# A change to a kernel

A Trainium2 kernel in raw Bass. Each change is traced through the code before it is run; then its result is given, and at the end why.

## The inputs

From the reference program:

~~~python
kernel_name = 'mk_conv_attn_hybrid_d4_conv_nhwc768_r4_3de461'
~~~

The reference program's inputs, by name, type and shape:

~~~text
x: float32 [4, 48, 48, 192]
L0_conv_rope_cos: float32 [2304, 12]
L0_conv_rope_sin: float32 [2304, 12]
L0_conv_Wq: float32 [96, 192]
L0_conv_Wk: float32 [96, 192]
L0_conv_Wv: float32 [96, 192]
L0_conv_q_bias: float32 [96]
L0_conv_v_bias: float32 [96]
L0_conv_Wp: float32 [192, 96]
L0_conv_bp: float32 [192]
L1_conv_w1: complex64 [4, 48, 48]
L1_conv_b1: complex64 [4, 48]
L1_conv_w2: complex64 [4, 48, 48]
L1_conv_b2: complex64 [4, 48]
L1_conv_Wb: float32 [192, 192]
L1_conv_bb: float32 [192]
L2_attn_Wq: float32 [192, 192]
L2_attn_bq: float32 [192]
L2_attn_Wk: float32 [192, 192]
L2_attn_bk: float32 [192]
L2_attn_Wv: float32 [192, 192]
L2_attn_bv: float32 [192]
L2_attn_Wc: float32 [192, 192]
L2_attn_bc: float32 [192]
L2_ffn_switch_w: float32 [192, 8]
L2_ffn_switch_b: float32 [8]
L2_ffn_w1: float32 [8, 192, 768]
L2_ffn_b1: float32 [8, 768]
L2_ffn_w2: float32 [8, 768, 192]
L2_ffn_b2: float32 [8, 192]
L3_attn_Wq: float32 [192, 192]
L3_attn_bq: float32 [192]
L3_attn_Wk: float32 [192, 192]
L3_attn_bk: float32 [192]
L3_attn_Wv: float32 [192, 192]
L3_attn_bv: float32 [192]
L3_ffn_weight: float32 [192, 192]
~~~

## The kernel

This version passes the check below. Parts that the changes do not touch are left out, as marked.

~~~python
import concourse.bass as bass
from concourse import mybir
from contextlib import ExitStack
F32, BF16, I32 = mybir.dt.float32, mybir.dt.bfloat16, mybir.dt.int32
ALU = mybir.AluOpType
ACT = mybir.ActivationFunctionType
X = mybir.AxisListType.X
P = 128
def allocators(nc, ctx, stage):
    ctx.enter_context(nc.cleanup_on_exit())
    def sb(name, shape, dtype):
        return ctx.enter_context(nc.sbuf_tensor(f"{stage}_{name}", shape, dtype))
    def ps(name, shape, dtype):
        return ctx.enter_context(nc.psum_tensor(f"{stage}_{name}", shape, dtype))
    def sem(name):
        return nc.alloc_semaphore(f"{stage}_{name}")
    return sb, ps, sem
class GroupNorm:
    def __init__(self, nc, sb, ps, sem, images, N, C, group_mean, identity):
        self.nc, self.images, self.N, self.HC = nc, images, N, C // 2
        self.TILES = N // P
        self.CHUNKS = 6
        self.W = N // self.CHUNKS
        self.TPC = self.TILES // self.CHUNKS
# ... lines 25 to 36 left out
        self.tr_full, self.tr_free = sem("tr_full"), sem("tr_free")
        self.moments_ready, self.group_ready = sem("moments_ready"), sem("group_ready")
        self.var_ready, self.std_ready, self.normed = sem("var_ready"), sem("std_ready"), sem("normed")
# ... lines 40 to 46 left out
    def each_image(self, eng, body):
        with eng.Fori(0, self.images // 2 - 1) as pair:
            for i in range(2):
                for c in range(self.CHUNKS):
                    body(pair * 2 + i, i, c, 2)
        for i in range(2):
            for c in range(self.CHUNKS):
                body(self.images - 2 + i, i, c, 1 - i)
    def load(self, sp, b, i, image, first=False):
# ... lines 56 to 117 left out
    def normalise(self, dve, i, c):
        for half in range(2):
            part = self.xn[i][0:self.HC, half, c * self.W:(c + 1) * self.W]
# ... lines 121 to 123 left out
def rope_projections(nc, x, w_qkv, rotation, cos, sin, group_mean, ident, q_parts, k_parts, v_rows, heads, eps):
    images, N, C = x.shape
    HC = C // 2
    D = cos.shape[0]
    d = D // heads
    with ExitStack() as ctx:
        sb, ps, sem = allocators(nc, ctx, "rope")
# ... lines 131 to 136 left out
        CH, W, TPC = gn.CHUNKS, gn.W, gn.TPC
# ... lines 138 to 145 left out
        consts_in = sem("consts_in")
# ... lines 147 to 297 left out
def softmax_heads(nc, q_parts, k_parts, q_runs, k_runs, v_rows, ident, m_rows, out_rows, N, d, scale):
# ... lines 299 to 302 left out
    TILES = N // P
# ... lines 304 to 307 left out
    GROUP = 4
    PIECES = 3
    PT = TILES // PIECES
    CHUNKS = [(c, min(512, N - c)) for c in range(0, N, 512)]
# ... lines 312 to 316 left out
    DEEP = 3
    LONG = 10
    with ExitStack() as ctx:
        sb, ps, sem = allocators(nc, ctx, "softmax")
# ... lines 321 to 337 left out
        ident_in = sem("ident_in")
# ... lines 339 to 347 left out
        copied, stored, ones_set = sem("copied"), sem("stored"), sem("ones_set")
# ... lines 349 to 440 left out
        def _(pe):
            def max_chunk(h, i, m, first=False):
# ... lines 443 to 448 left out
                for g in range(4):
                    rows = j * P + 32 * g
# ... lines 451 to 573 left out
def attention_output(nc, x, head_rows, w_out, expand, y, heads, d):
    images, N, C = x.shape
    D = heads * d
    CH = 6
    W = N // CH
    TPC = W // P
# ... lines 580 to 582 left out
    with ExitStack() as ctx:
        sb, ps, sem = allocators(nc, ctx, "attn_out")
        w = sb("w_out", [D + 1, C], F32)
        copy_rows = sb("copy_rows", [heads * S, S, D], F32)
        rows = [sb(f"rows{i}", [D + 1, N], F32) for i in range(2)]
# ... lines 588 to 592 left out
        consts_in, ones_row = sem("consts_in"), sem("ones_row")
        rows_in = [sem(f"rows_in{i}") for i in range(2)]
        inverted, spread, scaled = sem("inverted"), sem("spread"), sem("scaled")
        x_in, projected, added, stored = [sem(f"x_in{i}") for i in range(2)], sem("projected"), sem("added"), [sem(f"stored{i}") for i in range(2)]
        block = ctx.enter_context(nc.Block())
        ROWS_DMAS = heads + 1
        def tokens(of, b, c):
            return of[b, c * W:(c + 1) * W, :].rearrange("(t p) c -> p t c", p=P)
        def each_image(eng, body):
            with eng.Fori(0, images // 2 - 1) as pair:
                for i in range(2):
                    body(pair * 2 + i, i, True)
            for i in range(2):
                body(images - 2 + i, i, i == 0)
# ... lines 607 to 655 left out
        def _(dve):
# ... lines 657 to 659 left out
            def add(b, c):
# ... lines 661 to 665 left out
            def image(b, i, following):
                for c in range(CH):
                    dve.wait_ge(spread, b * CH + c + 1)
                    part = rows[i][0:D, c * W:(c + 1) * W]
# ... lines 670 to 685 left out
def fourier_front(nc, x, w_bias, group_mean, ident, row_dft, y, spectrum, eps):
    images, N, C = x.shape
    HC = C // 2
    TWO, OUT = row_dft.shape
    with ExitStack() as ctx:
        sb, ps, sem = allocators(nc, ctx, "fft_front")
# ... lines 692 to 696 left out
        CH, W, TPC = gn.CHUNKS, gn.W, gn.TPC
# ... lines 698 to 705 left out
        consts_in = sem("consts_in")
        biased, added = sem("biased"), sem("added")
        stored, spectrum_out = ([sem(f"{n}{i}") for i in range(2)] for n in ("stored", "spectrum_out"))
# ... lines 709 to 822 left out
def fourier_mix(nc, spectrum, column_dft, mix, mix_bias, column_inverse, ident, mixed):
    images, H, _, KW, C = spectrum.shape
# ... lines 825 to 829 left out
    with ExitStack() as ctx:
        sb, ps, sem = allocators(nc, ctx, "fft_mix")
# ... lines 832 to 840 left out
        consts_in, columns_in = sem("consts_in"), sem("columns_in")
        full, free, stored, negated = sem("full"), sem("free"), sem("stored"), sem("negated")
# ... lines 843 to 945 left out
def fourier_back(nc, mixed, row_inverse, x, y):
    images, N, C = x.shape
    OUT, TWO = row_inverse.shape
    TILES = N // TWO
    PAIRS = TILES // 2
    PER = 4
    DEEP = 3
    with ExitStack() as ctx:
        sb, ps, sem = allocators(nc, ctx, "fft_back")
        w = sb("row_inverse", [OUT, TWO], F32)
        rows = [sb(f"rows{i}", [OUT, PER, C], F32) for i in range(DEEP)]
# ... lines 957 to 959 left out
        consts_in = sem("consts_in")
        loaded, stored = ([sem(f"{n}{i}") for i in range(DEEP)] for n in ("loaded", "stored"))
        full, added = sem("full"), sem("added")
        block = ctx.enter_context(nc.Block())
        CH = TILES // PER
# ... lines 965 to 1007 left out
    def __init__(self, nc, sb, ps, sem, N, C, identity, turned=None):
        self.nc, self.N, self.C, self.HC = nc, N, C, C // 2
        self.TILES = N // P
        self.CHUNKS = 6
        self.W = N // self.CHUNKS
        self.TPC = self.TILES // self.CHUNKS
# ... lines 1014 to 1020 left out
        self.x_loaded, self.tr_full, self.tr_free = sem("x_loaded"), sem("tr_full"), sem("tr_free")
        self.var_ready, self.std_ready, self.normed = sem("var_ready"), sem("std_ready"), sem("normed")
# ... lines 1023 to 1026 left out
    def load(self, sp, b, image, first=False):
# ... lines 1028 to 1067 left out
def wide_attention(nc, x, w_qk, w_v, w_out, out_bias, ident, y, eps, scale):
    images, N, C = x.shape
    HC = C // 2
    TILES = N // P
    ROWS = N // C
    CHUNKS = [(c, min(512, N - c)) for c in range(0, N, 512)]
    TGROUPS = [(t, min(4, TILES - t)) for t in range(0, TILES, 4)]
    with ExitStack() as ctx:
        sb, ps, sem = allocators(nc, ctx, "wide")
# ... lines 1077 to 1090 left out
        consts_in, res_in, res_biased, stored = sem("consts_in"), sem("res_in"), sem("res_biased"), sem("stored")
# ... lines 1092 to 1103 left out
        OVER = C - P
# ... lines 1105 to 1138 left out
        def _(pe):
# ... lines 1140 to 1160 left out
            def short_parts(i):
                for c, (at, width) in enumerate(CHUNKS):
                    rows = slice(c % 2 * OVER, c % 2 * OVER + OVER)
# ... lines 1164 to 1192 left out
            pe.wait_ge(consts_in, 112)
# ... lines 1194 to 1251 left out
        def _(dve):
# ... lines 1253 to 1270 left out
            def image(b, with_next):
# ... lines 1272 to 1283 left out
                for m in range(TILES // 3):
                    for f in range(2):
                        n = 2 * m + f
                        dve.wait_ge(out_full, b * OUTS + n + 1)
                        rows = residual[:, f, 2 * m:2 * m + 2, :].rearrange("p j c -> p (j c)")
                        nc.vector.tensor_tensor(rows, bank(n)[0:HC, 0:2 * C], rows, ALU.add).then_inc(out_added, 1)
# ... lines 1290 to 1295 left out
class TokenNorm:
    def __init__(self, nc, sb, ps, sem, rows, tiles, C, identity):
        self.nc, self.R, self.T, self.HC, self.identity = nc, rows, tiles, C // 2, identity
        self.W = rows * tiles
# ... lines 1300 to 1302 left out
        self.normal = [sb(f"normal{i}", [rows, tiles, C], F32) for i in range(2)]
        self.xn = [sb(f"xn{i}", [self.HC + 1, 2, self.W], F32) for i in range(2)]
        self.turned = [ps(f"turned{i}", [P, 512], F32) for i in range(2)]
        self.var_ready, self.std_ready, self.normed = sem("var_ready"), sem("std_ready"), sem("normed")
        self.tr_full, self.tr_free, self.ones_row = sem("tr_full"), sem("tr_free"), sem("ones_row")
# ... lines 1308 to 1311 left out
    def find_moments(self, dve, i, x, eps):
# ... lines 1313 to 1319 left out
        nc.vector.tensor_scalar(self.var[i][:, :], self.moments[i][:, :, 1], eps, None, ALU.add).then_inc(self.var_ready, 1)
# ... lines 1321 to 1323 left out
    def normalise(self, dve, k, i, x, first=False):
        nc = self.nc
        dve.wait_ge(self.std_ready, k + 1)
        if not first:
            dve.wait_ge(self.tr_full, 2 * (k - 1))
# ... lines 1329 to 1333 left out
        last.then_inc(self.normed, 1)
    def transposes(self, pe, k, i, first=False):
        pe.wait_ge(self.normed, k + 1)
        for half in range(2):
# ... lines 1338 to 1343 left out
            last.then_inc(self.tr_full, 1)
    def copies(self, act, k, i, read, read_count):
        if read is not None:
            act.wait_ge(read, read_count)
        for half in range(2):
            act.wait_ge(self.tr_full, 2 * k + half + 1)
            self.nc.scalar.copy(self.xn[i][0:self.HC, half, :], self.turned[half][0:self.HC, 0:self.W]).then_inc(self.tr_free, 1)
def retention_projections(nc, x, rows, slots, top_probs, y, w_qk, w_v, ident, q_parts, k_parts, k_rows, v_rows, heads, eps):
    images, N, C = x.shape
    HC = C // 2
    d = C // heads
    CH = 6
    TPC = N // P // CH
    W = TPC * P
    CHUNKS = images * CH
    VH = CH // 2
    with ExitStack() as ctx:
        sb, ps, sem = allocators(nc, ctx, "ret_proj")
        identity = sb("identity", [P, P], F32)
        wqk, wv = sb("wqk", [HC + 1, 2, 2, 2, HC], F32), sb("wv", [HC + 1, 2, C], F32)
        slot, prob = sb("slot", [P, CHUNKS * TPC], I32), sb("prob", [P, CHUNKS * TPC], F32)
        found = [sb(f"found{i}", [P, TPC, C], F32) for i in range(3)]
        tokens = [sb(f"tokens{i}", [P, TPC, C], F32) for i in range(3)]
        norm = TokenNorm(nc, sb, ps, sem, P, TPC, C, identity)
# ... lines 1368 to 1373 left out
        consts_in, lists_in, padded = sem("consts_in"), sem("lists_in"), sem("padded")
        tokens_in, gathered, tokens_out = ([sem(f"{n}{i}") for i in range(3)] for n in ("tokens_in", "gathered", "tokens_out"))
# ... lines 1376 to 1382 left out
        def chunk_of(flat, k):
            return flat[bass.ds(k * W, W), :].rearrange("(t p) c -> p t c", p=P)
        def each_image(eng, body):
            with eng.Fori(0, images - 1) as b:
                for c in range(CH):
                    body(b, c, 3)
            for c in range(CH):
                body(images - 1, c, CH - 1 - c)
        @block.sync
        def _(sp):
            def load(k, i, first=False):
                if not first:
                    sp.wait_ge(norm.normed, k - 2)
                    sp.wait_ge(tokens_out[i], k // 3 * 16)
                sp.dma_start(tokens[i][:, :, :], chunk_of(x_flat, k)).then_inc(tokens_in[i], 16)
            def store_tokens(k, i):
                sp.wait_ge(collected, k + 1)
                sp.dma_start(chunk_of(y_flat, k), tokens[i][:, :, :]).then_inc(tokens_out[i], 16)
            sp.dma_start(slot[:, :], slots).then_inc(lists_in, 16)
            sp.dma_start(prob[:, :], top_probs).then_inc(lists_in, 16)
            for k in range(3):
                load(k, k, first=True)
            for to, of in [(identity[:, :], ident), (wqk[:, :, :, :, :], w_qk), (wv[:, :, :], w_v)]:
                sp.dma_start(to, of).then_inc(consts_in, 16)
# ... lines 1407 to 1434 left out
        def _(pool):
# ... lines 1436 to 1439 left out
            pool.wait_ge(lists_in, 32)
            for k in range(CHUNKS):
                if k >= 3:
                    pool.wait_ge(collected, k - 2)
                for t in range(TPC):
                    at = k * TPC + t
                    pool.indirect_dma_start(found[k % 3][:, t, :], None, rows,
                                            bass.IndirectOffsetOnAxis(ap=slot[:, at:at + 1], axis=0)).then_inc(gathered[k % 3], 16)
        @block.tensor
        def _(pe):
# ... lines 1450 to 1466 left out
            pe.wait_ge(consts_in, 48)
# ... lines 1468 to 1496 left out
        def _(dve):
            def collect(k, i3, i2):
                dve.wait_ge(gathered[i3], (k // 3 + 1) * TPC * 16)
                dve.wait_ge(tokens_in[i3], (k // 3 + 1) * 16)
# ... lines 1501 to 1524 left out
                  .then_inc(split_done, 1)
            dve.wait_ge(lists_in, 32)
            collect(0, 0, 0)
# ... lines 1528 to 1534 stand in the diff
    T = images * N // P
    CH = 6
# ... lines 1537 to 1542 stand in the diff
        w = sb("w", [HC + 1, 2, E], F32)
        code = sb("code", [P, E], F32)
        own_row = sb("own_row", [P, T], F32)
# ... lines 1546 to 1554 stand in the diff
        mark_bf = sb("mark_bf", [P, E, T], BF16)
        sums = [sb(f"sums{i}", [P, E, T], F32) for i in range(2)]
        kept = sb("kept", [P, E, T], F32)
        count_bf = sb("count_bf", [P, E], BF16)
        threshold, trial, step, taken = (sb(n, [P, E], I32) for n in ("threshold", "trial", "step", "taken"))
        room = sb("room", [P, E], F32)
        slot_f, placed = sb("slot_f", [P, T], F32), sb("placed", [P, T], F32)
        slot = sb("slot", [P, T], I32)
# ... lines 1563 to 1578 stand in the diff
            return flat[bass.ds(at, W), :].rearrange("(t p) c -> p t c", p=P)
        def each_image(eng, body):
            with eng.Fori(0, images - 1) as b:
                for c in range(CH):
                    body(b, c, 3)
            for c in range(CH):
                body(images - 1, c, CH - 1 - c)
        @block.sync
        def _(sp):
            for to, of in [(identity[:, :], ident), (w[:, :, :], w_route), (code[:, :], expert_code),
                           (own_row[:, :], token_row), (before_f32[:, :], earlier)]:
                sp.dma_start(to, of).then_inc(consts_in, 16)
            def body(b, c, left):
                k = b * CH + c
                if left >= 3:
                    sp.wait_ge(norm.normed, k + 1)
                    load(k + 3, c % 3)
                if left >= 1:
                    sp.wait_ge(norm.normed, k + 2)
                    store(k + 1, (c + 1) % 2)
            def load(k, i):
                sp.dma_start(fresh[i][:, :, :], chunk_of(x_flat, k * W)).then_inc(fresh_in[i], 16)
            def store(k, i):
                sp.dma_start(chunk_of(rows, k * W + E * capacity), norm.normal[i][:, :, :]).then_inc(own_rows[i], 16)
            for k in range(3):
                load(k, k)
# ... lines 1605 to 1639 stand in the diff
                pe.wait_ge(marked, n)
                for to, of in ((within, before), (column, ones)):
                    for i in range(2):
                        last = nc.tensor.matmul(to[:, i, 0:HE * T], of[:, :],
                                                mark_bf[:, i * HE:(i + 1) * HE, :].rearrange("p e t -> p (e t)"),
                                                start=True, stop=True)
                last.then_inc(prefixed, 1)
# ... lines 1647 to 1652 stand in the diff
                pe.wait_ge(norm.tr_free, 2 * k + 2)
                pe.wait_ge(logits_copied, k)
                for t in range(TPC):
                    nc.tensor.matmul(logit_bank[:, t, :], xn[:, 0, t * P:(t + 1) * P], w[:, 0, :], start=True, stop=False)
                    last = nc.tensor.matmul(logit_bank[:, t, :], xn[0:HC, 1, t * P:(t + 1) * P], w[0:HC, 1, :],
                                            start=False, stop=True)
                last.then_inc(logits_full, 1)
                if left >= 1:
                    norm.transposes(pe, k + 1, (c + 1) % 2)
            norm.transposes(pe, 0, 0, first=True)
            each_image(pe, body)
            with pe.Fori(0, BITS + 1) as i:
                pe.wait_ge(counted, i + 1)
# ... lines 1666 to 1671 stand in the diff
                k = b * CH + c
                if left >= 2:
                    norm.root(act, k + 2, c % 2)
                if left >= 1:
                    norm.copies(act, k + 1, (c + 1) % 2, logits_full, k)
# ... lines 1677 to 1683 left out
        def _(dve):
            def counts(compare, bits):
# ... lines 1686 to 1688 left out
                with nc.allow_low_precision("counts"):
                    nc.vector.reduce_sum(count_bf[:, :], mark[:, :, :], axis=X).then_inc(counted, 1)
            def places(n, marks):
# ... lines 1692 to 1703 left out
                for i in range(2):
                    nc.vector.tensor_copy(sums[other][:, i * HE:(i + 1) * HE, :].rearrange("p e t -> p (e t)"), within[:, i, 0:HE * T])
                dve.drain()
                nc.vector.tensor_tensor(sums[other][:, :, 1:T], sums[other][:, :, 1:T], sums[now][:, :, 0:T - 1], ALU.add)
                dve.drain()
                return sums[other]
            def moments(k, i3, i2):
                dve.wait_ge(fresh_in[i3], (k // 3 + 1) * 16)
                norm.find_moments(dve, i2, fresh[i3], eps)
# ... lines 1713 to 1719 stand in the diff
                    moments(k + 2, (c + 2) % 3, c % 2)
                dve.wait_ge(logits_full, k + 1)
                nc.vector.tensor_scalar(logits[:, bass.ds(k * TPC, TPC), :], logit_bank[:, :, :], 1.0, None, ALU.mult)\
                  .then_inc(logits_copied, 1)
# ... lines 1724 to 1729 stand in the diff
            dve.drain()
            nc.vector.tensor_tensor(exps[:, :, :], logits[:, :, :], top[:, :].unsqueeze(2).to_broadcast([P, T, E]), ALU.subtract)\
              .then_inc(shifted, 1)
            dve.wait_ge(exponentiated, 1)
            nc.vector.reduce_max(peak[:, :], exps[:, :, :], axis=X)
            nc.vector.reduce_sum(total[:, :], exps[:, :, :], axis=X)
            dve.drain()
            nc.vector.reciprocal(total[:, :], total[:, :])
# ... lines 1738 to 1744 stand in the diff
            nc.vector.tensor_reduce(first[:, :], hot_by_token[:, :, :], axis=X, op=ALU.min)
            dve.drain()
            nc.vector.tensor_tensor(hot[:, :, :], first[:, :].unsqueeze(1).to_broadcast([P, E, T]),
                                    code[:, :].unsqueeze(2).to_broadcast([P, E, T]), ALU.is_equal)
# ... lines 1749 to 1755 stand in the diff
            nc.vector.tensor_tensor(value[:, :, :], value[:, :, :], kept[:, :, :], ALU.add)
            dve.drain()
            with dve.Fori(0, BITS) as i:
# ... lines 1759 to 1762 left out
                nc.vector.scalar_tensor_tensor(taken[:, :], count_bank[:, 0:E], float(capacity), step[:, :], ALU.is_ge, ALU.mult)
# ... lines 1764 to 1783 left out
            nc.vector.tensor_scalar(room[:, :], code[:, :], float(E), float(capacity), ALU.add, ALU.mult)
            dve.drain()
            nc.vector.tensor_tensor(place[:, :, :], place[:, :, :], room[:, :].unsqueeze(2).to_broadcast([P, E, T]), ALU.add)
            dve.drain()
            nc.vector.tensor_tensor(place[:, :, :], place[:, :, :], kept[:, :, :], ALU.mult)
            nc.vector.tensor_reduce(placed[:, :], kept[:, :, :].rearrange("p e t -> p t e"), axis=X, op=ALU.add)
            dve.drain()
# ... lines 1791 to 1807 stand in the diff
    W = TPC * TP
    with ExitStack() as ctx:
        sb, ps, sem = allocators(nc, ctx, "experts")
        identity = sb("identity", [P, P], F32)
        tokens = [sb(f"tokens{i}", [TP, TILES, C], F32) for i in range(2)]
        results = [sb(f"results{i}", [TP, TILES, C], F32) for i in range(2)]
# ... lines 1814 to 1817 left out
        b2 = [sb(f"b2_{i}", [TP, C], F32) for i in range(2)]
        turned = [sb(f"turned{i}", [P, 2, capacity], F32) for i in range(2)]
        hidden = [sb(f"hidden{i}", [P, FT, W], F32) for i in range(2)]
# ... lines 1821 to 1827 stand in the diff
        block = ctx.enter_context(nc.Block())
        NT, NH, NO = 2 * CHUNKS, FT * CHUNKS, 2 * CHUNKS
        WEIGHT_DMAS = 9
        def expert_rows(e):
            return rows[bass.ds(e * capacity, capacity), :].rearrange("(t p) c -> p t c", p=TP)
        def each_expert(eng, body):
            with eng.Fori(0, E // 2 - 1) as pair:
                for i in range(2):
                    body(pair * 2 + i, i, True)
            for i in range(2):
                body(E - 2 + i, i, i == 0)
        def chunk_after(e, i, c):
            return (e, i, c + 1) if c + 1 < CHUNKS else (e + 1, 1 - i, 0)
        def bank_of(i, c, f):
# ... lines 1842 to 1849 stand in the diff
                               (w1[i][0:P - HC, :, 1, :], low[OVER:HC, :, 1, :]), (w1[i][P - HC:P, :, 1, :], high[:, :, 1, :]),
                               (w1_over[i][OVER:P, :, :], high[HC - OVER:HC, :, 0, :]), (w1_over[i][0:OVER, :, :], low[0:OVER, :, 1, :]),
# ... lines 1852 to 1883 stand in the diff
                    last = nc.tensor.transpose(tr_bank[part][:, t * TP:(t + 1) * TP],
                                               tokens[i][:, c * TPC + t, part * OVER:part * OVER + P], identity[0:TP, 0:TP])
                last.then_inc(tr_full, 1)
            def widen(e, i, c, fs, first=False):
                if fs[0] == 0:
                    if c == 0:
                        pe.wait_ge(weights_in[i], (e - i + 2) * (WEIGHT_DMAS * 8))
                    pe.wait_ge(tr_copied, e * NT + 2 * c + 2)
# ... lines 1892 to 1897 left out
                for f in fs:
                    part = slice(0, OVER) if f % 2 else slice(OVER, P)
                    nc.tensor.matmul(bank_of(i, c, f)[:, 0:W], w1_over[i][part, f // 2, :], turned[i][part, 1 - f % 2, chunk],
                                     start=False, stop=True).then_inc(hid_full, 1)
            def narrow(e, i, c, half):
                if half == 0:
                    pe.wait_ge(hid_done, e * NH + (c + 1) * FT)
                pe.wait_ge(out_done, e * NO + c * 2 + half - 1 if c or half else e * NO)
# ... lines 1906 to 1925 left out
            pe.wait_ge(ident_in, 16)
# ... lines 1927 to 1932 left out
        def _(act):
            def activate(e, i, c, first=False):
                if c == 0:
                    act.wait_ge(weights_in[i], (e - i + 2) * (WEIGHT_DMAS * 8))
                if not first:
                    act.wait_ge(out_full, e * NO + c * 2 - 2)
# ... lines 1939 to 1949 left out
        def _(dve):
            def copy_turned(e, i, g):
                c, part = divmod(g, 2)
                dve.wait_ge(tr_full, e * NT + g + 1)
                nc.vector.tensor_copy(turned[i][:, part, c * W:(c + 1) * W], tr_bank[part][:, 0:W]).then_inc(tr_copied, 1)
            def take_results(e, i, c, half):
                if c == 0 and half == 0:
                    dve.wait_ge(weights_in[i], (e - i + 2) * (WEIGHT_DMAS * 8))
                    dve.wait_ge(stored[i], (e - i) * 8)
                dve.wait_ge(out_full, e * NO + c * 2 + half + 1)
                t = c * TPC + 2 * half
                nc.vector.tensor_tensor(results[i][:, t:t + 2, :],
                                        out_bank[half][0:TP, 0:2 * C].rearrange("p (t c) -> p t c", c=C),
                                        b2[i][:, :].unsqueeze(1).to_broadcast([TP, 2, C]), ALU.add).then_inc(out_done, 1)
# ... lines 1964 to 1972 left out
def retention_heads(nc, q_parts, k_parts, q_runs, k_runs, v_rows, decay, out_rows, N, d):
# ... lines 1974 to 1977 left out
    TILES = N // P
# ... lines 1979 to 1984 left out
    with ExitStack() as ctx:
        sb, ps, sem = allocators(nc, ctx, "retention")
# ... lines 1987 to 2000 left out
        copied, stored = sem("copied"), [sem(f"stored{i}") for i in range(2)]
# ... lines 2002 to 2013 left out
        def _(sp):
# ... lines 2015 to 2020 left out
            def store(h, half):
                sp.wait_ge(copied, h * 2 + half + 1)
                for g in range(4):
                    at = half * HALF + g * VC
                    sp.dma_start(out_rows[h, :, at:at + VC], result[half][32 * g:32 * g + d, :]).then_inc(stored[half], 16)
# ... lines 2026 to 2040 left out
            for half in range(2):
                sp.wait_ge(stored[half], n_heads * 64)
# ... lines 2043 to 2083 left out
        def _(dve):
            def head(h, first=False):
                for n in range(STEPS):
# ... lines 2087 to 2089 left out
                    nc.vector.tensor_tensor(weights[n % 4][:, 0:2 * QC].rearrange("p (c q) -> p c q", c=2),
                                            scores[n % 2][:, 0:2, 0:QC],
                                            table[:, table_at(n):table_at(n) + 2 * QC].rearrange("p (c q) -> p c q", c=2),
                                            ALU.mult).then_inc(decayed, 1)
# ... lines 2094 to 2112 left out
        def _(act):
            def copy_sums(h, half):
                act.wait_ge(valued, h * STEPS + (half + 1) * TILES)
                act.wait_ge(stored[half], h * 64)
# ... lines 2117 to 2131 left out
def retention_output(nc, x, head_rows, k_rows, group_mean, w_t, ident, y, heads, eps):
    images, N, C = x.shape
# ... lines 2134 to 2136 left out
    U = N // J // 2
# ... lines 2138 to 2140 left out
    TPC = HH // 2
    FW = N // 2
    CH = 6
    W = N // CH
    with ExitStack() as ctx:
        sb, ps, sem = allocators(nc, ctx, "ret_out")
# ... lines 2147 to 2149 left out
        rows = [sb(f"rows{i}", [HC, N], F32) for i in range(2)]
        keys = [sb(f"keys{i}", [HC, N], F32) for i in range(2)]
        tokens = sb("tokens", [U, 2, heads, C], F32)
# ... lines 2153 to 2156 left out
        norm = TokenNorm(nc, sb, ps, sem, U, TPC, C, identity)
# ... lines 2158 to 2160 left out
        consts_in, signed = sem("consts_in"), sem("signed")
        rows_in = [sem(f"rows_in{i}") for i in range(2)]
        tokens_in, stored = ([sem(f"{n}{i}") for i in range(4)] for n in ("tokens_in", "stored"))
# ... lines 2164 to 2175 left out
        def each_image(eng, body):
            with eng.Fori(0, images - 1) as b:
                for c in range(8):
                    body(b, c, 8)
            for c in range(8):
                body(images - 1, c, 7 - c)
        @block.sync
        def _(sp):
            def load_rows(b, rh):
                image_rows = head_rows[bass.ds(b * heads, heads), :, :].rearrange("h r n -> (h r) n")
                sp.dma_start(rows[rh][:, :], image_rows[rh * HC:(rh + 1) * HC, :]).then_inc(rows_in[rh], 16)
                sp.dma_start(keys[rh][:, :], k_rows[b, rh * HC:(rh + 1) * HC, :]).then_inc(rows_in[rh], 16)
            def load_tokens(b, rh, f):
                sp.dma_start(quarter(rh, f), by_rows(x[b, :, :])[f, :, rh * HH:(rh + 1) * HH, :]).then_inc(tokens_in[2 * rh + f], 16)
            for to, of in [(identity[:, :], ident), (mean_matrix[:, :], group_mean), (raw[:, :, :], w_t)]:
                sp.dma_start(to, of).then_inc(consts_in, 16)
# ... lines 2192 to 2195 left out
            def half(b, rh, following):
# ... lines 2197 to 2200 left out
                for f in range(2):
                    sp.wait_ge(added, m * 4 + 2 * f + 2)
                    sp.dma_start(by_rows(y[b, :, :])[f, :, rh * HH:(rh + 1) * HH, :], quarter(rh, f)).then_inc(stored[2 * rh + f], 16)
                    if following:
                        sp.wait_ge(stored[2 * rh + f], (b + 1) * 16)
# ... lines 2206 to 2211 left out
            for i in range(4):
                sp.wait_ge(stored[i], images * 16)
        @block.gpsimd
        def _(pool):
            def add_keys(b, rh):
                pool.wait_ge(rows_in[rh], (b + 1) * 32)
                nc.gpsimd.tensor_tensor(rows[rh][:, :], rows[rh][:, :], keys[rh][:, :], ALU.add).then_inc(keyed, 1)
# ... lines 2219 to 2225 left out
        def _(pe):
# ... lines 2227 to 2261 left out
            pe.wait_ge(consts_in, 48)
# ... lines 2263 to 2270 left out
        def _(act):
# ... lines 2272 to 2274 left out
            def normalise_heads(m, rh):
                act.wait_ge(rstd_found, m + 1)
                for f in range(2):
                    part = rows[rh][:, f * FW:(f + 1) * FW]
                    nc.scalar.activation(part, part, ACT.Identity, bias=offset[rh][:, :], scale=rstd[rh][:, :]).then_inc(headed, 1)
# ... lines 2280 to 2290 left out
            act.wait_ge(consts_in, 48)
# ... lines 2292 to 2299 left out
        def _(dve):
# ... lines 2301 to 2306 left out
            def head_mean(m, rh):
# ... lines 2308 to 2314 left out
                nc.vector.tensor_tensor(spread[:, :], spread[:, :], moments[rh][:, 1:2], ALU.add).then_inc(moments_ready, 1)
            def head_var(m):
                dve.wait_ge(group_ready, m * 2 + 2)
                nc.vector.tensor_scalar(var[:, :], grouped[0:HC, 0:1], eps, None, ALU.add).then_inc(var_found, 1)
# ... lines 2319 to 2324 left out
            def add_rows(b, m, rh, f):
                dve.wait_ge(tokens_in[2 * rh + f], (b + 1) * 16)
                for i in range(TURNS):
                    dve.wait_ge(rows_turned, m * 2 * TURNS + f * TURNS + i + 1)
                    to = quarter(rh, f).rearrange("p h (j r) -> p j h r", r=d)[:, i * JG:(i + 1) * JG, :, :]
                    nc.vector.tensor_tensor(to, bank[(f * TURNS + i) % 2][0:U, 0:JG * HC].rearrange("p (j h r) -> p j h r", h=HH, r=d),
                                            to, ALU.add).then_inc(rows_added, 1)
                dve.drain()
            def body(b, c, left):
# ... lines 2334 to 2342 left out
                nc.vector.tensor_tensor(chunk(c), product[0:U, 0:TPC, 0:C], chunk(c), ALU.add).then_inc(added, 1)
# ... lines 2344 to 2363 left out
def dit_blocks(nc, x, first, fourier, wide, experts, retention, sign_w, tables, out):
    images, N, C = x.shape
    def scratch(name, shape, dtype=F32):
        return nc.dram_tensor(name, shape, dtype).ap()
    x1, x2, x3, x4 = (scratch(f"x{i}", x.shape) for i in range(1, 5))
    ident = tables["ident"]
    heads, d = 8, 12
    D = heads * d
# ... lines 2372 to 2381 left out
    biased = scratch("biased", x.shape)
    spectrum, mixed = (scratch(n, (images, H, 2, KW, C)) for n in ("spectrum", "mixed"))
    fourier_front(nc, x1, fourier["w_bias"], tables["groups"], ident, tables["row_dft"], biased, spectrum, 1e-5)
    fourier_mix(nc, spectrum, tables["column_dft"], fourier["mix"], fourier["mix_bias"], tables["column_inverse"], ident, mixed)
    fourier_back(nc, mixed, tables["row_inverse"], biased, x2)
    wide_attention(nc, x2, wide["w_qk"], wide["w_v"], wide["w_out"], wide["b_out"], ident, x3, 1e-5, C ** -0.5)
    E = experts["w_in"].shape[0]
# ... lines 2389 to 2398 stand in the diff
    ret_rows = scratch("ret_out", (images * heads, d, N))
    retention_projections(nc, x3, rows, slots, top_probs, x4, retention["w_qk"], retention["w_v"], ident, q3, k3, k_rows, v3, heads, 1e-5)
    retention_heads(nc, q3, k3, [(0, 3), (1, 2), (2, 1)], [(0, 3), (0, 2), (0, 1)], v3, tables["decay"], ret_rows, N, d)
    retention_output(nc, x4, ret_rows, k_rows, tables["head_mean"], sign_w, ident, out, heads, 1e-5)
# ... lines 2403 to 2418 left out
def shape_tables(images, N, C, H, W, E, capacity):
# ... lines 2420 to 2427 left out
    tables = {
# ... lines 2429 to 2431 left out
        "expert_code": np.tile(np.arange(-E, 0), (P, 1)),
# ... lines 2433 to 2438 left out
def kernel(**inputs):
# ... lines 2440 to 2444 left out
    B, H, W, C = x.shape
    N, HC = H * W, C // 2
    E = given["L2_ffn_w1"].shape[0]
    capacity = int(1.25 * B * N / E)
# ... lines 2449 to 2462 left out
        for part, v in enumerate((w.real, w.imag)):
# ... lines 2464 to 2479 left out
    w_out = np.zeros((P, 4, C), np.float32)
# ... lines 2481 to 2486 left out
    experts = {"w_route": by_halves(g("switch_w"), g("switch_b")),
# ... lines 2488 to 2501 left out
    tokens = place("in", {"x": x.reshape(B, N, C)})["x"]
# ... lines 2503 to 2510 left out
~~~

## The check

Each version is built for the chip and then run in the instruction-level simulator with its race detector on. The run must end, and the outputs must be finite and agree with the reference within bounds. A version can fail by a data race, a semaphore race, a deadlock, NaN or inf, wrong values, a read of memory that it has not written, or a refusal by the build. The simulator fills memory that was never written with NaN and refuses most reads of bytes that still belong to an earlier tile.

## Change 1, to the kernel above

~~~diff
--- before.py
+++ after.py
@@ -1528,7 +1528,7 @@
             norm.normalise(dve, 0, 0, tokens[0], first=True)
             collect(1, 1, 1)
             each_image(dve, body)
-def route_tokens(nc, x, w_route, expert_code, token_row, earlier, ident, rows, slots, top_probs, capacity, eps):
+def route_tokens(nc, x, w_route, expert_code, token_row, earlier, ident, rows, slots, lists, top_probs, capacity, eps):
     images, N, C = x.shape
     HC = C // 2
     E = w_route.shape[2]
@@ -1537,6 +1537,9 @@
     TPC = N // P // CH
     W = TPC * P
     CHUNKS = images * CH
+    TP = lists.shape[0]
+    LISTS = lists.shape[1]
+    GROUP = T // 6
     with ExitStack() as ctx:
         sb, ps, sem = allocators(nc, ctx, "route")
         identity = sb("identity", [P, P], F32)
@@ -1546,9 +1549,10 @@
         before_f32, before, ones = sb("before_f32", [P, P], F32), sb("before", [P, P], BF16), sb("ones", [P, P], BF16)
         norm = TokenNorm(nc, sb, ps, sem, P, TPC, C, identity)
         fresh = [sb(f"fresh{i}", [P, TPC, C], F32) for i in range(3)]
-        ZP = 96
-        zeros = sb("zeros", [ZP, capacity // ZP * C], F32)
-        tokens = sb("tokens", [P, T, C], F32)
+        counting, in_tile, own_token = sb("counting", [P, P], F32), sb("in_tile", [P, T, TP], F32), sb("own_token", [P, T], F32)
+        of_tile = sb("of_tile", [P, T, LISTS], F32)
+        tile_no, place_no = sb("tile_no", [P, T], F32), sb("place_no", [P, T], F32)
+        list_f, list_rows = sb("list_f", [TP, LISTS], F32), sb("list_rows", [TP, LISTS], I32)
         logits, exps, hot_by_token = (sb(n, [P, T, E], F32) for n in ("logits", "exps", "hot_by_token"))
         top, peak, total, prob, first = (sb(n, [P, T], F32) for n in ("top", "peak", "total", "prob", "first"))
         hot, value, mark = (sb(n, [P, E, T], F32) for n in ("hot", "value", "mark"))
@@ -1563,16 +1567,19 @@
         logit_bank = ps("logit_bank", [P, TPC, E], F32)
         count_bank = ps("count_bank", [P, 512], F32)
         within = ps("within", [P, 2, 512], F32)
+        list_bank = within[:, 0, :]
         column = ps("column", [P, 2, 512], F32)
-        consts_in, zeros_set, zeros_out = sem("consts_in"), sem("zeros_set"), sem("zeros_out")
-        logits_full, logits_copied, kept_copy = sem("logits_full"), sem("logits_copied"), sem("kept_copy")
+        consts_in, before_ready, counting_full = sem("consts_in"), sem("before_ready"), sem("counting_full")
+        logits_full, logits_copied = sem("logits_full"), sem("logits_copied")
+        tiles_marked, listed, lists_ready = sem("tiles_marked"), sem("listed"), sem("lists_ready")
         shifted, exponentiated = sem("shifted"), sem("exponentiated")
         counted, count_summed, ones_set = sem("counted"), sem("count_summed"), sem("ones_set")
         marked, prefixed, slots_ready = sem("marked"), sem("prefixed"), sem("slots_ready")
         fresh_in, own_rows = [sem(f"fresh_in{i}") for i in range(3)], [sem(f"own_rows{i}") for i in range(2)]
-        saved, scattered = sem("saved"), sem("scattered")
+        saved = sem("saved")
         block = ctx.enter_context(nc.Block())
         BASE, BITS = 0x3C000000, 26
+        ROUND = float(1 << 23)
         HE = E // 2
         x_flat = x.rearrange("b n c -> (b n) c")
         def chunk_of(flat, at):
@@ -1605,35 +1612,19 @@
             sp.wait_ge(norm.normed, 1)
             store(0, 0)
             each_image(sp, body)
-            sp.wait_ge(zeros_set, 1)
-            with sp.Fori(0, E) as e:
-                sp.dma_start(rows[bass.ds(e * capacity, capacity), :].rearrange("(p t) c -> p (t c)", p=ZP), zeros[:, :])\
-                  .then_inc(zeros_out, 16)
+            sp.wait_ge(lists_ready, 1)
+            sp.dma_start(lists, list_rows[:, :]).then_inc(saved, 16)
             sp.wait_ge(slots_ready, 1)
             sp.dma_start(slots, slot[:, :]).then_inc(saved, 16)
             sp.dma_start(top_probs, prob[:, :]).then_inc(saved, 16)
-            sp.wait_ge(saved, 32)
+            for i in range(2):
+                sp.wait_ge(own_rows[i], CHUNKS // 2 * 16)
+            sp.wait_ge(saved, 48)
         @block.gpsimd
         def _(pool):
-            nc.gpsimd.memset(zeros[:, :], 0.0).then_inc(zeros_set, 1)
-            pool.wait_ge(zeros_set, 1)
             nc.gpsimd.memset(ones[:, :], 1.0).then_inc(ones_set, 1)
             pool.wait_ge(ones_set, 1)
             norm.set_ones(pool)
-            def keep(k, i):
-                pool.wait_ge(norm.normed, k + 1)
-                pool.nop()
-                nc.gpsimd.tensor_copy(tokens[:, bass.ds(k * TPC, TPC), :], norm.normal[i][:, :, :]).then_inc(kept_copy, 1)
-            each_image(pool, lambda b, c, left: keep(b * CH + c, c % 2))
-            pool.wait_ge(kept_copy, CHUNKS)
-            for i in range(2):
-                pool.wait_ge(own_rows[i], CHUNKS // 2 * 16)
-            pool.wait_ge(zeros_out, E * 16)
-            pool.wait_ge(slots_ready, 1)
-            for t in range(T):
-                pool.indirect_dma_start(rows, bass.IndirectOffsetOnAxis(ap=slot[:, t:t + 1], axis=0), tokens[:, t, :], None)\
-                    .then_inc(scattered, 16)
-            pool.wait_ge(scattered, T * 16)
         @block.tensor
         def _(pe):
             def prefixes(n):
@@ -1647,6 +1638,8 @@
             pe.wait_ge(consts_in, 80)
             pe.wait_ge(norm.ones_row, 2)
             pe.wait_ge(ones_set, 1)
+            pe.wait_ge(before_ready, 1)
+            nc.tensor.matmul(count_bank[:, 0:P], ones[:, :], before[:, :], start=True, stop=True).then_inc(counting_full, 1)
             def body(b, c, left):
                 k = b * CH + c
                 xn = norm.xn[c % 2]
@@ -1666,6 +1659,12 @@
                 nc.tensor.matmul(count_bank[:, 0:E], ones[:, :], count_bf[:, :], start=True, stop=True).then_inc(count_summed, 1)
             prefixes(1)
             prefixes(2)
+            for g in range(T // GROUP):
+                pe.wait_ge(tiles_marked, g + 1)
+                for t in range(g * GROUP, (g + 1) * GROUP):
+                    last = nc.tensor.matmul(list_bank[0:TP, 0:LISTS], in_tile[:, t, :], of_tile[:, t, :],
+                                            start=(t == 0), stop=(t == T - 1))
+            last.then_inc(listed, 1)
         @block.scalar
         def _(act):
             def body(b, c, left):
@@ -1713,7 +1712,6 @@
             def body(b, c, left):
                 k = b * CH + c
                 if left >= 1:
-                    dve.wait_ge(kept_copy, k)
                     dve.wait_ge(own_rows[(c + 1) % 2], (b * (CH // 2) + (c + 1) // 2) * 16)
                     norm.normalise(dve, k + 1, (c + 1) % 2, fresh[(c + 1) % 3])
                 if left >= 2:
@@ -1724,6 +1722,11 @@
             moments(0, 0, 0)
             norm.normalise(dve, 0, 0, fresh[0], first=True)
             moments(1, 1, 1)
+            dve.wait_ge(consts_in, 80)
+            nc.vector.tensor_copy(before[:, :], before_f32[:, :]).then_inc(before_ready, 1)
+            dve.wait_ge(counting_full, 1)
+            nc.vector.tensor_copy(counting[:, :], count_bank[:, 0:P])
+            nc.vector.tensor_scalar(own_token[:, :], own_row[:, :], float(-E * capacity), None, ALU.add)
             each_image(dve, body)
             dve.drain()
             nc.vector.reduce_max(top[:, :], logits[:, :, :], axis=X)
@@ -1738,7 +1741,6 @@
             nc.vector.tensor_tensor(hot_by_token[:, :, :], exps[:, :, :], peak[:, :].unsqueeze(2).to_broadcast([P, T, E]), ALU.is_equal)
             dve.drain()
             nc.vector.tensor_tensor(prob[:, :], peak[:, :], total[:, :], ALU.mult)
-            dve.wait_ge(consts_in, 80)
             codes = code[:, :].unsqueeze(1).to_broadcast([P, T, E])
             nc.vector.tensor_tensor(hot_by_token[:, :, :], hot_by_token[:, :, :], codes, ALU.mult)
             dve.drain()
@@ -1749,7 +1751,6 @@
             dve.drain()
             nc.vector.tensor_tensor(value[:, :, :], hot[:, :, :], prob[:, :].unsqueeze(1).to_broadcast([P, E, T]), ALU.mult)
             nc.vector.tensor_scalar(kept[:, :, :], hot[:, :, :], 1.0, None, ALU.subtract)
-            nc.vector.tensor_copy(before[:, :], before_f32[:, :])
             nc.vector.memset(threshold[:, :], BASE)
             nc.vector.memset(step[:, :], 1 << (BITS - 1))
             dve.drain()
@@ -1791,17 +1792,39 @@
             nc.vector.tensor_reduce(slot_f[:, :], place[:, :, :].rearrange("p e t -> p t e"), axis=X, op=ALU.add)
             nc.vector.tensor_scalar(placed[:, :], placed[:, :], -1.0, 1.0, ALU.mult, ALU.add)
             dve.drain()
+            nc.vector.tensor_scalar(place_no[:, :], slot_f[:, :], 1.0 / TP, 0.5 / TP - 0.5, ALU.mult, ALU.add)
+            dve.drain()
+            nc.vector.tensor_scalar(tile_no[:, :], place_no[:, :], ROUND, None, ALU.add)
+            dve.drain()
+            nc.vector.tensor_scalar(tile_no[:, :], tile_no[:, :], -ROUND, None, ALU.add)
+            dve.drain()
+            nc.vector.scalar_tensor_tensor(place_no[:, :], tile_no[:, :], float(-TP), slot_f[:, :], ALU.mult, ALU.add)
+            dve.drain()
+            nc.vector.scalar_tensor_tensor(tile_no[:, :], placed[:, :], float(2 * LISTS), tile_no[:, :], ALU.mult, ALU.add)
+            dve.drain()
+            for g in range(T // GROUP):
+                part = slice(g * GROUP, (g + 1) * GROUP)
+                nc.vector.tensor_tensor(in_tile[:, part, :], counting[:, 0:TP].unsqueeze(1).to_broadcast([P, GROUP, TP]),
+                                        place_no[:, part].unsqueeze(2).to_broadcast([P, GROUP, TP]), ALU.is_equal)
+                for t in range(g * GROUP, (g + 1) * GROUP):
+                    last = nc.vector.tensor_scalar(of_tile[:, t, :], counting[:, 0:LISTS], tile_no[:, t:t + 1], own_token[:, t:t + 1],
+                                                   ALU.is_equal, ALU.mult)
+                last.then_inc(tiles_marked, 1)
+            dve.wait_ge(listed, 1)
+            nc.vector.tensor_scalar(list_f[:, :], list_bank[0:TP, 0:LISTS], float(E * capacity), None, ALU.add)
+            dve.drain()
+            nc.vector.tensor_copy(list_rows[:, :], list_f[:, :]).then_inc(lists_ready, 1)
             nc.vector.tensor_tensor(placed[:, :], placed[:, :], own_row[:, :], ALU.mult)
             dve.drain()
             nc.vector.tensor_tensor(slot_f[:, :], slot_f[:, :], placed[:, :], ALU.add)
             dve.drain()
             nc.vector.tensor_copy(slot[:, :], slot_f[:, :]).then_inc(slots_ready, 1)
-def run_experts(nc, rows, w_in, b_in, w_out, b_out, ident, capacity):
+def run_experts(nc, rows, lists, w_in, b_in, w_out, b_out, ident, capacity):
     E, HC, _, F = w_in.shape
     C = 2 * HC
     OVER = C - P
     FT = F // P
-    TP = 120
+    TP = lists.shape[0]
     TILES = capacity // TP
     CHUNKS = 3
     TPC = TILES // CHUNKS
@@ -1821,7 +1844,8 @@
         tr_bank = [ps(f"tr_bank{i}", [P, 512], F32) for i in range(2)]
         hid_bank = [ps(f"hid_bank{i}", [P, 512], F32) for i in range(4)]
         out_bank = [ps(f"out_bank{i}", [P, 512], F32) for i in range(2)]
-        ident_in = sem("ident_in")
+        from_rows = sb("from_rows", [TP, E * TILES], I32)
+        ident_in, lists_in = sem("ident_in"), sem("lists_in")
         tokens_in, weights_in, stored = ([sem(f"{n}{i}") for i in range(2)] for n in ("tokens_in", "weights_in", "stored"))
         tr_full, tr_copied, hid_full, hid_done, out_full, out_done = (
             sem(n) for n in ("tr_full", "tr_copied", "hid_full", "hid_done", "out_full", "out_done"))
@@ -1842,8 +1866,6 @@
             return hid_bank[((i * CHUNKS + c) * FT + f) % 4]
         @block.sync
         def _(sp):
-            def load_tokens(e, i):
-                sp.dma_start(tokens[i][:, :, :], expert_rows(e)).then_inc(tokens_in[i], 16)
             def load_weights(e, i):
                 low, high = (w_in[e, :, half, :].rearrange("c (n r f) -> c n r f", r=2, f=P) for half in range(2))
                 for to, of in [(w1[i][0:HC, :, 0, :], low[:, :, 0, :]), (w1[i][HC:P, :, 0, :], high[0:P - HC, :, 0, :]),
@@ -1852,32 +1874,42 @@
                                (b1[i][:, :], b_in[e, :, :]), (w2[i][:, :, :], w_out[e, :, :, :]),
                                (b2[i][:, :], b_out[e, :].partition_broadcast(TP))]:
                     sp.dma_start(to, of).then_inc(weights_in[i], 16)
+            sp.dma_start(from_rows[:, :], lists).then_inc(lists_in, 16)
             sp.dma_start(identity[:, :], ident).then_inc(ident_in, 16)
             for i in range(2):
-                load_tokens(i, i)
                 load_weights(i, i)
             with sp.Fori(0, E // 2 - 1) as pair:
                 for i in range(2):
                     e = pair * 2 + i
-                    sp.wait_ge(tr_full, (e + 1) * NT)
-                    load_tokens(e + 2, i)
                     sp.wait_ge(out_done, (e + 1) * NO)
                     load_weights(e + 2, i)
         @block.gpsimd
         def _(pool):
-            with pool.Fori(0, E // 2) as pair:
-                for i in range(2):
-                    pool.wait_ge(out_done, (pair * 2 + i + 1) * NO)
-                    pool.nop()
-                    pool.dma_start(expert_rows(pair * 2 + i), results[i][:, :, :]).then_inc(stored[i], 16)
+            def gather(e):
+                for c in range(CHUNKS):
+                    if e >= 2:
+                        pool.wait_ge(tr_full, (e - 2) * NT + 2 * c + 2)
+                    for t in range(c * TPC, (c + 1) * TPC):
+                        at = e * TILES + t
+                        pool.indirect_dma_start(tokens[e % 2][:, t, :], None, rows,
+                                                bass.IndirectOffsetOnAxis(ap=from_rows[:, at:at + 1], axis=0)).then_inc(tokens_in[e % 2], 16)
+            pool.wait_ge(lists_in, 16)
+            for e in range(3):
+                gather(e)
+            for e in range(E):
+                if e + 3 < E:
+                    gather(e + 3)
+                pool.wait_ge(out_done, (e + 1) * NO)
+                pool.nop()
+                pool.dma_start(expert_rows(e), results[e % 2][:, :, :]).then_inc(stored[e % 2], 16)
             for i in range(2):
                 pool.wait_ge(stored[i], E // 2 * 16)
         @block.tensor
         def _(pe):
             def turn(e, i, g, first=False):
                 c, part = divmod(g, 2)
-                if g == 0:
-                    pe.wait_ge(tokens_in[i], (e - i + 2) * 8)
+                if part == 0:
+                    pe.wait_ge(tokens_in[i], (e - i) * (TILES * 8) + (c + 1) * TPC * 16)
                 if not first or g >= 2:
                     pe.wait_ge(tr_copied, e * NT + g - 1)
                 for t in range(TPC):
@@ -2389,10 +2421,11 @@
     T = images * N // P
     capacity = int(1.25 * images * N / E)
     rows = scratch("expert_rows", (E * capacity + images * N, C))
-    slots, top_probs = scratch("slots", (P, T), I32), scratch("top_probs", (P, T))
+    TP = 120
+    slots, top_probs, lists = scratch("slots", (P, T), I32), scratch("top_probs", (P, T)), scratch("lists", (TP, E * capacity // TP), I32)
     route_tokens(nc, x3, experts["w_route"], tables["expert_code"], tables["token_row"], tables["earlier"], ident,
-                 rows, slots, top_probs, capacity, 1e-5)
-    run_experts(nc, rows, experts["w_in"], experts["b_in"], experts["w_out"], experts["b_out"], ident, capacity)
+                 rows, slots, lists, top_probs, capacity, 1e-5)
+    run_experts(nc, rows, lists, experts["w_in"], experts["b_in"], experts["w_out"], experts["b_out"], ident, capacity)
     heads, d = 12, 16
     q3, k3 = scratch("ret_q", (images, 3, C, N), BF16), scratch("ret_k", (images, 3, C, N), BF16)
     k_rows, v3 = scratch("ret_k_rows", (images, C, N)), scratch("ret_v", (images * heads, P, N // P, 32))
~~~

### Trace

1. The diff, in order.
   - `route_tokens` gains `lists`; `TP`, `LISTS` and `GROUP` are derived. `zeros` and `tokens` go; `counting`, `in_tile`, `own_token`, `of_tile`, `tile_no`, `place_no`, `list_f`, `list_rows` come. `list_bank` aliases `within[:, 0, :]`. Semaphores are swapped and `ROUND` is added.
   - SP drops the zero fill, stores `lists`, and waits `own_rows` and `saved` 48. Pool loses the token copy and scatter.
   - PE adds the counting matmul and the list matmuls. DVE moves the `consts_in` wait and `before` earlier, drops `kept_copy`, and computes tile and place numbers.
   - `run_experts`: SP token loads become Pool indirect gathers on `tokens_in`; stores become an unrolled loop; the PE wait in `turn` becomes per chunk.
   - `dit_blocks` creates and passes `lists`.

2. Does the counting matmul find its data? DVE waits `consts_in` 80, copies `before`, and increments `before_ready`. PE waits that and `ones_set`, then writes `count_bank[:, 0:P]` and raises `counting_full`, which DVE awaits before reading. PE issued `norm.transposes(pe, 0, 0, first=True)` only later, but DVE's first `normalise` does not depend on it. No cycle. The later writes of `count_bank` wait for `counted`, which DVE raises after its copy.

3. Is `normal[i]` still protected without `kept_copy`? The only other reader printed is the SP store, and DVE still waits `own_rows[(c + 1) % 2]` for `(b * (CH // 2) + (c + 1) // 2) * 16`: for c=0 zero further stores, for c=1 one per image. That closes it. SP now holds the final `own_rows` waits that Pool had.

4. Can the list matmuls overwrite `within` while DVE reads it? `list_bank` shares the bank with `within[:, 0, :]`. PE waits `tiles_marked` 1, which DVE raises after both `places` calls, on an in-order queue behind their `dve.drain()`. The group runs `start` at t=0 to `stop` at t=T-1 in one bank with no other group between. `listed` then gates DVE's read. Closed. Operands are fp32 in SBUF, TP=120 columns stationary.

5. Are the list numbers right? With TP=120, `place_no = slot/120 + 0.5/120 - 0.5`, then `+ROUND`, `-ROUND` with ROUND = 8388608.
   - Slot 120: 0.50417; the sum is above 2^23, spacing 1, so it rounds to 8388609 and `tile_no` is 1. Place 0. Right.
   - Slot 239: 1.49583 gives 1, place 119. Right.
   - Slot 0: -0.49583; the sum 8388607.504 is below 2^23, where fp32 spacing is 0.5, so it rounds to 8388607.5. Subtracting leaves `tile_no` -0.5, not 0.
   - Then `place_no = -0.5 * -120 + 0 = 60`. `in_tile` marks row 60, but `of_tile` compares integer `counting` with -0.5 and matches nothing.
   - The same holds while (slot+0.5)/120 - 0.5 < -0.25, that is slots 0 to 29. Slot 30 gives -0.2458, rounds to 8388608 and is right.

   `room` is `(code + E) * capacity`, 0 for expert 0, and `expert_rows(0)` begins at row 0, so these are zero-based positions of expert 0. Their list entries keep the default `E * capacity`, the first own row, so 30 tokens of expert 0 would receive the first token's result. Finite, but wrong. The VectorE page of the Trainium skill gives fp32 arithmetic inside, so nothing rounds it back.

6. Do the gathers deadlock against the stores? `gather(3)` waits `tr_full` of expert 1 before the store of expert 0. Expert 1's results use `results[1]` with `stored[1]` at 0, so it proceeds. `gather(4)` needs expert 2 turned; its `take_results` waits `stored[0]` 16, whose store was issued in iteration e=0, earlier. The last trips have no gather. Weights for e+2 wait `out_done` of e, which does not depend on the store of e. Closed.

7. Is `tokens` overwritten early? `gather(2)` chunk c waits `tr_full` 2c+2, which follows both parts' transposes of that chunk in expert 0. Closed. The two parts of one chunk read the same tiles, and `part == 0` waits for both.

8. Can different increments meet the `tokens_in` wait? For expert 0, PE waits `tokens_in[0]` at `(c + 1) * TPC * 16`. `gather(0)` has no wait between chunks, so all TILES = 3·TPC indirect DMAs are issued back to back, each adding 16 to the same semaphore. At chunk 0 the wait is for TPC·16 while up to 3·TPC·16 are outstanding. The DMA page of the Trainium skill states that a Pool DMA's increment arrives as sixteen separate +1 from engines that finish independently, and that a threshold with two DMAs in flight on one semaphore can be met by the later one's early completions. So chunk 1's increments can fill chunk 0's count while a chunk 0 row is unlanded.

   Does something later separate them? Before, the wait `(e - i + 2) * 8` covered the one DMA outstanding. Now `gather(2)` chunk 0 waits only `tr_full` 2, so its increments can also arrive while PE waits for chunk 1 or 2 of expert 0. Elsewhere, in `collect`, `gathered[i3]` is waited for the whole group of `(k // 3 + 1) * TPC * 16`, with reuse held back by `collected`. Here the partial threshold is not so guarded. Issue order on the Pool queue does not close it, since the same page says DMAs on one queue are not ordered in completion.

9. Do gathers meet stores in `rows`? Lists hold indices from `E * capacity` up; stores write rows below `E * capacity`. Real bytes are disjoint. Whether the detector takes the whole `rows` extent for an indirect source cannot be told from the printed lines.

10. Initialisation: `from_rows` is loaded under `lists_in`, which Pool awaits. `list_rows` is complete from `list_f`, and every named own row is stored before the stage ends. Closed. Space: `in_tile` replaces `tokens` in kind; the total cannot be formed.

11. Two faults remain: the shared-semaphore wait of step 8, met in the first expert while the run is under way, and the rounding of step 5, which shows only when outputs are compared. The first is expected to be reported first, as a semaphore race on `tokens_in`; if the detector accepted that order, wrong values would be expected instead.

Verdict before the run: it fails with a semaphore race (chance of passing: 8 in 100).

### Result

The version failed with a semaphore race.

~~~text
SemaphoreRace: PE (I-30379) waits for semaphore $102 experts_tokens_in0 >= 64, which can be met by Pool (I-30045) (incremented it to 16), Pool (I-30048) (incremented it to 32), Pool (I-30051) (incremented it to 48), Pool (I-30054) (incremented it to 64) and also by Pool (I-30069) (incremented it to 144), Pool (I-30072) (incremented it to 160), Pool (I-30075) (incremented it to 176), Pool (I-30078) (incremented it to 192): on hardware the wait may pass after either.
~~~

## Trying a fix

Step 8 found this: `64` is chunk 0's `TPC * 16` for expert 0, and `144` to `192` are chunk 2's gathers on the same `experts_tokens_in0`. Each chunk needs its own semaphore, which keeps the per-chunk start. Step 5's rounding fault is mended through `ROUND`.

~~~diff
--- before.py
+++ after.py
@@ -1580,5 +1580,5 @@
         block = ctx.enter_context(nc.Block())
         BASE, BITS = 0x3C000000, 26
-        ROUND = float(1 << 23)
+        ROUND = float(3 << 22)
         HE = E // 2
         x_flat = x.rearrange("b n c -> (b n) c")
@@ -1847,5 +1847,6 @@
         from_rows = sb("from_rows", [TP, E * TILES], I32)
         ident_in, lists_in = sem("ident_in"), sem("lists_in")
-        tokens_in, weights_in, stored = ([sem(f"{n}{i}") for i in range(2)] for n in ("tokens_in", "weights_in", "stored"))
+        tokens_in = [[sem(f"tokens_in{i}_{c}") for c in range(CHUNKS)] for i in range(2)]
+        weights_in, stored = ([sem(f"{n}{i}") for i in range(2)] for n in ("weights_in", "stored"))
         tr_full, tr_copied, hid_full, hid_done, out_full, out_done = (
             sem(n) for n in ("tr_full", "tr_copied", "hid_full", "hid_done", "out_full", "out_done"))
@@ -1893,5 +1894,5 @@
                         at = e * TILES + t
                         pool.indirect_dma_start(tokens[e % 2][:, t, :], None, rows,
-                                                bass.IndirectOffsetOnAxis(ap=from_rows[:, at:at + 1], axis=0)).then_inc(tokens_in[e % 2], 16)
+                                                bass.IndirectOffsetOnAxis(ap=from_rows[:, at:at + 1], axis=0)).then_inc(tokens_in[e % 2][c], 16)
             pool.wait_ge(lists_in, 16)
             for e in range(3):
@@ -1910,5 +1911,5 @@
                 c, part = divmod(g, 2)
                 if part == 0:
-                    pe.wait_ge(tokens_in[i], (e - i) * (TILES * 8) + (c + 1) * TPC * 16)
+                    pe.wait_ge(tokens_in[i][c], (e - i + 2) * (TPC * 8))
                 if not first or g >= 2:
                     pe.wait_ge(tr_copied, e * NT + g - 1)
~~~

Each wait now counts all `TPC` gathers of its chunk. The next gathers on that semaphore follow `tr_full`, hence the wait. Four semaphores are added. `ROUND` is 12582912, so sums near it have spacing 1 on both sides and slots 0 to 29 get tile 0. The open risks are left-out uses of `tokens_in` and the detector's view of gathers beside stores in `rows`. Chance of passing: 80 in 100.

The patched version passed the check.

The pass confirms that the count on each chunk's own semaphore closes the race; the patched version was not run on a chip. The patch cures the fault, keeps the per-chunk start and costs four semaphores. "Each chunk needs its own semaphore" is too strong: one wait for the whole expert's total would also do, giving up that start. No run tested the `ROUND` line alone, so it is not proven.

## Why change 1 failed

The rule is from the DMA page of the Trainium skill: each Pool DMA's 16 arrives as independent +1s, so where several DMAs are in flight on one semaphore, a later one's +1s can meet a wait meant for an earlier one before that one's data has landed. A transpose could otherwise read an unlanded tile; the page records stale data from such sharing on trn2, so a chip can be harmed. Before the change one DMA per expert fed the semaphore, and the next load waited `tr_full` for the whole expert.

The trace in hindsight. The forecast was right. Step 8 decided it; it pictured chunk 1's increments where the message names chunk 2's, the same hazard. Step 5's arithmetic recounts correctly: slots 0 to 29 give `tile_no` -0.5. That those slots hold tokens rests on left-out lines of the place computation. The failing run stopped on the semaphore race, and the patched version changed `ROUND` along with the semaphores. Step 9's doubt is settled for the check: the patched version still gathers from `rows` beside the stores, and it passed.

To carry over. When one load becomes several DMAs on one semaphore, check every partial threshold: the wait must count the full total of its own group, and every increment that it does not count must be ordered after the wait or after the increments that it counts. Where neither order holds, a semaphore for each separately awaited group, with its reuse held back until after the wait, is one cure; a wait for the whole total or an added order between the groups is another.
